# A change to a kernel

A Trainium2 kernel in raw Bass. Each change is traced through the code before it is run; then its result is given, and at the end why.

## The inputs

From the reference program:

~~~python
kernel_name = 'mk_gnn_resnorm_d2_gnn_r32_732ed7'
~~~

The reference program's inputs, by name, type and shape:

~~~text
x: float32 [50000, 128]
src: int32 [25000]
dst: int32 [25000]
edge_attr_128: float32 [25000, 128]
edge_weight1: float32 [25000, 1]
L0_gnn_W1: float32 [2, 128, 128]
L0_gnn_root1: float32 [128, 128]
L0_gnn_b1: float32 [128]
L0_gnn_W2: float32 [2, 128, 128]
L0_gnn_root2: float32 [128, 128]
L0_gnn_b2: float32 [128]
L1_gnn_u: float32 [64, 128]
L1_gnn_W1a: float32 [256, 256]
L1_gnn_b1a: float32 [256]
L1_gnn_W1b: float32 [256, 128]
L1_gnn_b1b: float32 [128]
L1_gnn_W2a: float32 [384, 256]
L1_gnn_b2a: float32 [256]
L1_gnn_W2b: float32 [256, 128]
L1_gnn_b2b: float32 [128]
~~~

## The kernel

This version passes the check below. Parts that the changes do not touch are left out, as marked.

~~~python
from contextlib import ExitStack
import concourse.bass as bass
from concourse import mybir
from concourse.bass import IndirectOffsetOnAxis
ALU = mybir.AluOpType
ACT = mybir.ActivationFunctionType
F32 = mybir.dt.float32
F32R = mybir.dt.float32r
BF16 = mybir.dt.bfloat16
I32 = mybir.dt.int32
AX = mybir.AxisListType
P = 128
D = 128
H = 256
U = 4
NODES = U * P
V = 2
EDGES = V * P
INV = D
DEST = D + 1
ROW = D + 2
# ... lines 22 to 28 left out
class Group:
    def __init__(self, i, c, count, size, rows, on=True):
        self.i, self.c, self.count, self.size, self.rows, self.on = i, c, count, size, rows, on
        self.static = isinstance(i, int)
    @property
    def number(self):
        return self.i * UNROLL + self.c
    def real(self):
        return self.on and (not self.static or 0 <= self.number < self.count)
    def last(self):
        return self.static and self.number == self.count - 1
    def back(self, n):
        return Group(self.i, self.c - n, self.count, self.size, self.rows, self.on)
    def slot(self, slots):
        return self.c % slots
    def turn(self, slots):
        return self.i * (UNROLL // slots) + self.c // slots
    def follows(self, n):
        return not self.static or self.number >= n
    def done(self, per_group):
        return self.number * per_group + per_group
# ... lines 50 to 55 left out
def build(nc, x, src, dst, edge_attr, edge_weight, W1, root1, b1, W2, root2, b2,
          u_glob, W1a, b1a, W1b, b1b, W2a, b2a, W2b, b2b, out):
    N, E = x.shape[0], src.shape[0]
# ... lines 59 to 62 left out
    NT = NODE_GROUPS * U
# ... lines 64 to 66 left out
    SUMMED = E + P
# ... lines 68 to 73 left out
    def run_steps(eng, lag, tail, step, edges=True, nodes=True):
# ... lines 75 to 84 left out
    with ctx:
        def sb(name, shape, dt=F32):
            return ctx.enter_context(nc.sbuf_tensor(name, shape, dt))
        def pb(name, shape, dt=F32):
            return ctx.enter_context(nc.psum_tensor(name, shape, dt))
        def sem(name):
            return nc.alloc_semaphore(name=name)
# ... lines 92 to 96 left out
        messages = [nc.dram_tensor(f"messages{k}", (SUMMED + N, ROW if k == 0 else D), F32).ap() for k in range(3)]
        ident = sb("ident", [P, P])
        node_iota = sb("node_iota", [P, P])
        node_iota_u = sb("node_iota_u", [P, P])
# ... lines 101 to 143 left out
        rel_all = sb("rel_all", [P, NT])
        inv_all = sb("inv_all", [P, NT])
        w1 = sb("w1", [P, 2, D])
        w2 = sb("w2", [P, 2, D])
        r1 = sb("r1", [P, D])
        r2 = sb("r2", [P, D])
        w1a = sb("w1a", [P, 2, H])
# ... lines 151 to 156 stand in the diff
        b1_col = sb("b1_col", [P, 1])
        b2_bc = sb("b2_bc", [P, D])
        b2_part = sb("b2_part", [P, 3, D], BF16)
# ... lines 160 to 172 left out
        rowsT = sb("rowsT", [P, 2, EDGES])
        part0 = sb("part0", [P, 2, V, D])
        mess1 = sb("mess1", [P, 4, V, ROW])
        mess = sb("mess", [P, 4, V, D])
        edgeT_hi, edgeT_lo = sb("edgeT_hi", [P, 2, V * EDGES], F32R), sb("edgeT_lo", [P, 2, V * EDGES], F32R)
        edge_hid = sb("edge_hid", [P, 2, 2, EDGES])
        node_in = sb("node_in", [P, 8, U, D])
        window1 = sb("window1", [P, 4, U, ROW])
        window = sb("window", [P, 4, U, D])
        onehot = sb("onehot", [P, 2, U, P])
# ... lines 183 to 188 stand in the diff
        stats = sb("stats", [P, 4, U, 6])
        mv = sb("mv", [P, 4, U, 2])
        std = sb("std", [P, 4, U])
# ... lines 192 to 194 left out
        bank = [banks[:, k, :] for k in range(8)]
        def tiles(b):
            return b[:, :].rearrange("p (u f) -> p u f", u=U)
        def at_group(t, g):
            return t[:, bass.ds(g.number, 1), :].rearrange("p a v -> p (a v)")
        def split_product(pe, h, parts, first=True, last=True):
            passes = [p for w_hi, w_lo, x_hi, x_lo in parts for p in ((w_hi, x_hi), (w_lo, x_hi), (w_hi, x_lo))]
            for k, (w, xx) in enumerate(passes):
                mm = pe.matmul(h, w, xx, start=(first and k == 0), stop=(last and k == len(passes) - 1))
            return mm
        s_gathers = sem("gathers_released")
# ... lines 206 to 213 stand in the diff
                self.s_T = sem(name + "_rows_transposed")
                self.s_xT = sem(name + "_rowsT_copied")
                self.s_mm = sem(name + "_products")
                self.s_t0 = sem(name + "_part0_ready")
                self.s_ms = sem(name + "_messages_ready")
            def gather(self, pool, g, top):
                fetch_sources(pool, g.back(-1), self.s_idx, self.s_T)
                gather_rows(pool, g, top, self.table, self.s_idx, self.s_got, self.s_T)
# ... lines 222 to 247 stand in the diff
                        act.wait_ge(self.s_ms, g.back(2).done(1))
                    act.wait_ge(self.s_mm, g.done(1))
                    for v in range(V):
                        a = act.activation(part0[:, g.slot(2), v, :], bank[1 + g.slot(2)][:, v * 2 * D:v * 2 * D + D], ACT.Copy,
                                           scale=at_group(weights, g)[:, v:v + 1])
                    a.then_inc(self.s_t0, 1)
            def mixed(self, dve, g, weights):
                if g.real():
                    if g.follows(4):
                        dve.wait_ge(self.s_put[g.slot(4)], g.back(4).landed(16, 4))
                    if self.buffer is mess1:
                        dve.tensor_copy(mess1[:, g.slot(4), :, INV:ROW], ends_all[:, bass.ds(g.number, 1), :, :].rearrange("p a v e -> p (a v) e"))
                    dve.wait_ge(self.s_t0, g.done(1))
                    for v in range(V):
                        d = dve.scalar_tensor_tensor(out=self.buffer[:, g.slot(4), v, 0:D],
# ... lines 263 to 266 left out
            def store(self, sp, g):
                store_messages(sp, g, self.out_rows, self.buffer, self.s_ms, self.s_put)
# ... lines 269 to 273 left out
        def gather_rows(pool, g, top, table, s_idx, s_got, s_T):
            if g.real():
# ... lines 276 to 281 left out
                for v in range(V):
                    pool.indirect_dma_start(erows[:, g.slot(8), v, :], None, table,
                                            IndirectOffsetOnAxis(ap=src_now[:, g.slot(8), v:v + 1], axis=0),
                                            bounds_check=top, oob_is_err=False).then_inc(s_got[g.slot(4)], 16)
        def store_messages(sp, g, out_rows, buffer, s_ms, s_put):
            if g.real():
                at = sp.snap(g.base()) if not g.static else g.base()
                sp.wait_ge(s_ms, g.done(1))
                old = (EDGES - NEW_IN_LAST) // V if g.last() else 0
                sp.dma_start(out_rows[bass.ds(at, EDGES), :].rearrange("(p v) f -> p v f", v=V)[old:P, :, :],
                             buffer[old:P, g.slot(4), :, :]).then_inc(s_put[g.slot(4)], 16)
# ... lines 293 to 297 left out
        class Programs:
            def __init__(self, sync, gpsimd, tensor, scalar, vector):
                self.sync, self.gpsimd, self.tensor, self.scalar, self.vector = sync, gpsimd, tensor, scalar, vector
# ... lines 301 to 307 left out
        def load_windows(sp, n, table, buffer, s_win, s_free, s_put):
            if n.real():
                if n.c % WINDOW_GROUPS == 0:
                    sp.load(regs, start_row[0:1, bass.ds(n.number * U, U * WINDOW_GROUPS)])
                if n.follows(4):
                    sp.wait_ge(s_free, n.back(4).done(1))
                if s_put is not None:
                    needed = [n.back(-AHEAD)] if not n.static or n.number else [n.back(-k) for k in range(AHEAD + 1)]
# ... lines 316 to 318 left out
                for t in range(U):
                    at = sp.snap(regs[(n.c % WINDOW_GROUPS) * U + t], min_val=0, max_val=SUMMED + N - P)
                    sp.dma_start(buffer[:, n.slot(4), t, :], table[bass.ds(at, P), :]).then_inc(s_win[n.slot(4)], 16)
        def four_nodes(table, at):
            return table[bass.ds(at, NODES), :].rearrange("(p u) f -> p u f", u=U)
        def tile_nodes(table, at):
            return table[bass.ds(at, NODES), :].rearrange("(u p) f -> p u f", p=P)
        def load_nodes(sp, n, table, view, s_in, s_used):
            if n.real():
                at = sp.snap(n.base()) if not n.static else n.base()
                if n.follows(4):
                    sp.wait_ge(s_used, n.back(4).done(1))
                sp.dma_start(node_in[:, n.slot(8), :, :], view(table, at)).then_inc(s_in[n.slot(4)], 16)
        def store_nodes(sp, n, table, view, buffer, s_ready, s_put):
            if n.real():
                at = sp.snap(n.base()) if not n.static else n.base()
                sp.wait_ge(s_ready, n.done(1))
# ... lines 336 to 346 stand in the diff
            for t in range(U):
                d = dve.tensor_scalar(onehot[:, n.slot(2), t, :], iota[:, :], rel_all[:, bass.ds(n.number * U + t, 1)],
                                      inv_all[:, bass.ds(n.number * U + t, 1)], ALU.is_equal, ALU.mult)
            d.then_inc(s_oh, 1)
        def spread(b, t):
            return b[:, :].rearrange("o (u t q) -> o t u q", u=U, t=U)[:, t, :, :]
        class Norm:
            def __init__(self, name, values, s_v):
                self.values, self.s_v = values, s_v
                self.s_bs = sem(name + "_stats_ready")
                self.s_mv = sem(name + "_moments_ready")
                self.s_sd = sem(name + "_deviation_ready")
                self.s_rs = sem(name + "_rstd_ready")
                self.s_nm = sem(name + "_shift_ready")
                self.s_y = sem(name + "_normed")
# ... lines 362 to 404 left out
        def sum_messages(table):
# ... lines 406 to 410 left out
            counts = window1[:, 2, 1, 0:U]
            shares = window1[:, 2, 2, 0:U]
            def node_group(number, first):
                with nc.Block() as block:
                    @block.sync
                    def _(sp):
                        sp.dma_start(edges, table[0:P, 0:D]).then_inc(s_in, 16)
                        sp.dma_start(ends, messages[0][0:P, INV:ROW]).then_inc(s_in, 16)
                        with sp.Fori(1, EDGE_TILES) as k:
                            at = sp.snap(k * P)
                            sp.wait_ge(s_mm_all, k)
                            sp.dma_start(edges, table[bass.ds(at, P), 0:D]).then_inc(s_in, 16)
                            sp.dma_start(ends, messages[0][bass.ds(at, P), INV:ROW]).then_inc(s_in, 16)
                        sp.wait_ge(s_all, 1)
                        width = table.shape[1]
                        sp.dma_start(tile_nodes(table, first + SUMMED), total[:, :, 0:width]).then_inc(s_out, 16)
                        sp.wait_ge(s_out, 16)
                    @block.tensor
                    def _(pe):
                        with pe.Fori(0, EDGE_TILES) as k:
                            pe.wait_ge(s_oh_all, k + 1)
                            for u in range(U):
                                mm = pe.matmul(bank[2 + u // 2][:, (u % 2) * 256:(u % 2) * 256 + D + 1], onehot[:, 0, u, :], edges_and_one,
# ... lines 434 to 436 left out
                    def _(dve):
                        dve.memset(window1[:, 0, 0, D:D + 1], 1.0)
                        dve.memset(total, 0.0).then_inc(s_sum, 1)
                        with dve.Fori(0, EDGE_TILES) as k:
                            dve.wait_ge(s_in, k * 32 + 32)
                            dve.tensor_tensor(rel, window1[:, 0, 1, DEST:ROW].to_broadcast([P, U]), starts[:, bass.ds(number * U, U)],
                                              ALU.subtract).then_inc(s_rl, 1)
                            dve.wait_ge(s_rl, k + 1)
                            dve.tensor_tensor(onehot[:, 0, :, :], node_iota[:, :].unsqueeze(1).to_broadcast([P, U, P]),
                                              rel.unsqueeze(2).to_broadcast([P, U, P]), ALU.is_equal).then_inc(s_oh_all, 1)
                            dve.wait_ge(s_mm_all, k + 1)
                            dve.wait_ge(s_sum, k + 1)
                            for b in range(2):
                                d = dve.tensor_tensor(window1[:, 1, 2 * b:2 * b + 2, 0:D + 1], window1[:, 1, 2 * b:2 * b + 2, 0:D + 1],
# ... lines 451 to 453 left out
                        dve.tensor_scalar(counts, window1[:, 1, :, D], 1.0, None, ALU.max).then_inc(s_sum, 1)
                        dve.tensor_tensor(window1[:, 1, :, DEST], starts[:, bass.ds(number * U, U)], node_col[:, :].to_broadcast([P, U]),
# ... lines 456 to 459 left out
                        for u in range(U):
                            dve.tensor_scalar(window1[:, 1, u, 0:D], window1[:, 1, u, 0:D], shares[:, u:u + 1], None, ALU.mult)
                        dve.memset(window1[:, 1, :, INV], 1.0).then_inc(s_all, 1)
                for s in summing:
                    nc.gpsimd.sem_clear(s)
                nc.all_engine_barrier()
            with nc.Fori(0, NODE_GROUPS - 1) as number:
                node_group(number, number * NODES)
# ... lines 468 to 474 stand in the diff
            s_T = sem("nodes1_x_transposed")
            s_hi = sem("nodes1_xT_high_ready")
            s_lo = sem("nodes1_xT_low_ready")
            s_oh = sem("nodes1_onehot_ready")
            s_ag = sem("nodes1_root_and_means")
# ... lines 480 to 488 left out
            def sync(sp, edges, nodes):
                joined = edges and nodes
                def step(g, n):
                    e.store(sp, g.back(3))
                    load_nodes(sp, n.back(-3), x, four_nodes, s_x, s_T)
                    load_windows(sp, n.back(-2), messages[0], window1, s_win, s_ag, e.s_put if joined else None)
                run_steps(sp, LAG, 0, step, edges, nodes)
                if edges:
                    all_stored(sp, e.s_put, 4)
            def gpsimd(pool, edges, nodes):
                top = pool.to_reg(N - 1)
                def step(g, n):
                    if not g.static or g.back(-2).number >= EARLY:
                        e.gather(pool, g.back(-2), top)
                    elif edges and g.back(-2).number == EARLY - 1:
                        fetch_sources(pool, g.back(-3), e.s_idx, e.s_T)
                    if n.real():
# ... lines 506 to 512 stand in the diff
                    if n.real():
                        if n.follows(1):
# ... lines 515 to 520 left out
                    if edges and g.static and g.number == 2:
                        transpose_ends(pe)
                    n1 = n.back(1)
                    if n1.real():
                        pe.wait_ge(s_lo, n1.done(1))
                        if n1.follows(2):
                            pe.wait_ge(s_x1T, n1.back(2).done(1))
                        sums = bank[4 + n1.slot(2)]
                        split_product(pe, sums[:, :], [(r1_hi[:, :], r1_lo[:, :], nodeT_hi[:, n1.slot(2), :], nodeT_lo[:, n1.slot(2), :])],
# ... lines 530 to 536 stand in the diff
                    n2 = n.back(2)
                    if n2.real():
                        pe.wait_ge(s_x1T, n2.done(1))
# ... lines 540 to 549 left out
                run_steps(pe, LAG, 2, step, edges, nodes)
            def scalar(act, edges, nodes):
                joined = edges and nodes
                def step(g, n):
                    if edges and g.static and g.number == 2:
                        act.wait_ge(s_mn, 1)
                    e.first_part(act, g.back(2), omu_mean if joined else omu_all)
                    n3 = n.back(3)
                    if n3.real():
                        if n3.follows(4):
                            act.wait_ge(s_px1[n3.slot(4)], n3.back(4).landed(16, 4))
                        act.wait_ge(s_T1, n3.done(1))
                        act.activation(x1[:, n3.slot(4), :, :], tiles(bank[6]), ACT.Copy).then_inc(s_x1, 1)
                    if n.real():
                        if n.follows(2):
                            act.wait_ge(s_ag, n.back(2).done(1))
                        act.wait_ge(s_T, n.done(1))
                        act.activation(nodeT_hi[:, n.slot(2), :], bank[3][:, :], ACT.Copy).then_inc(s_hi, 1)
                    e.copy_T(act, g)
                    n1 = n.back(1)
                    if n1.real():
                        if n1.follows(2):
                            act.wait_ge(s_r2, n1.back(2).done(1))
                        act.wait_ge(s_ag, n1.done(1))
                        act.activation(x1T[:, n1.slot(2), :], bank[4 + n1.slot(2)][:, :], ACT.Identity, bias=b1_col[:, :]).then_inc(s_x1T, 1)
                    store_nodes(act, n.back(4), x1_tab, four_nodes, x1, s_x1, s_px1)
                    store_nodes(act, n.back(4), z_tab, four_nodes, z, s_z, s_pz)
                run_steps(act, LAG, 4, step, edges, nodes)
                if nodes:
                    all_stored(act, s_px1, 4)
                    all_stored(act, s_pz, 4)
            def vector(dve, edges, nodes):
                joined = edges and nodes
                if edges:
                    edge_means(dve)
                    weights_low(dve)
                def step(g, n):
                    n3 = n.back(3)
                    if n3.real():
                        if n3.follows(4):
                            dve.wait_ge(s_pz[n3.slot(4)], n3.back(4).landed(16, 4))
# ... lines 591 to 599 stand in the diff
            signals = Signals()
            signals.e, signals.s_ag, signals.s_x1T, signals.s_x1, signals.s_z, signals.s_px1, signals.s_pz = e, s_ag, s_x1T, s_x1, s_z, s_px1, s_pz
            return Programs(sync, gpsimd, tensor, scalar, vector), signals
        def second_phase(first):
            e = ConvEdges("conv2", x1_tab, w2, messages[1], mess)
            s_x = sems("nodes2_z_loaded", 4)
            s_win = sems("nodes2_windows_loaded", 4)
            s_oh = sem("nodes2_onehot_ready")
            s_ag = sem("nodes2_means")
            s_put = sems("nodes2_y_stored", 4)
            norm = Norm("nodes2", [tiles(bank[4 + k]) for k in range(4)], s_ag)
            LAG = 8
            def sync(sp, edges, nodes):
                joined = edges and nodes
                def step(g, n):
                    e.store(sp, g.back(3))
                    load_windows(sp, n.back(-2), messages[1], window, s_win, s_ag, e.s_put if joined else None)
                run_steps(sp, LAG, 0, step, edges, nodes)
# ... lines 618 to 629 left out
            def tensor(pe, edges, nodes):
                joined = edges and nodes
                if joined:
                    finished(pe, first.e.s_xT, first.e.s_ms, first.s_x1T, first.s_x1, first.s_z)
                def step(g, n):
                    e.transposes(pe, g)
                    if n.real():
                        pe.wait_ge(s_win[n.slot(4)], n.landed(16 * U, 4))
                        pe.wait_ge(s_oh, n.done(1))
                        if n.follows(4):
                            pe.wait_ge(norm.s_y, n.back(4).done(1))
                        sums = bank[4 + n.slot(4)]
                        pe.matmul(sums[:, :], ones[:, :], b2_rows[:, :, :].rearrange("p u f -> p (u f)"), start=True, stop=False)
                        pe.wait_ge(s_x[n.slot(4)], n.landed(16, 4))
                        pe.matmul(sums[:, :], ident[:, :], node_in[:, n.slot(8), :, :].rearrange("p u f -> p (u f)"),
                                  start=False, stop=False)
                        for t in range(U):
                            mm = pe.matmul(tiles(sums)[:, t, :], onehot[:, n.slot(2), t, :], window[:, n.slot(4), t, :],
                                           start=False, stop=(t == U - 1))
                        mm.then_inc(s_ag, 1)
                    e.products(pe, g.back(1))
                run_steps(pe, LAG, 0, step, edges, nodes)
            def scalar(act, edges, nodes):
                joined = edges and nodes
                if joined:
                    finished(act, first.e.s_mm, first.e.s_ms, first.s_z)
                    all_stored(act, first.s_pz, 4)
                def step(g, n):
                    e.first_part(act, g.back(2), omu_mean if joined else omu_all)
                    norm.deviation(act, n.back(2))
                    e.copy_T(act, g)
                    norm.apply(act, n.back(3), s_put)
                    load_nodes(act, n.back(-3), z_tab, tile_nodes, s_x, s_ag)
                    store_nodes(act, n.back(4), y_tab, tile_nodes, done, norm.s_y, s_put)
                run_steps(act, LAG, 4, step, edges, nodes)
                if nodes:
                    all_stored(act, s_put, 4)
            def vector(dve, edges, nodes):
                joined = edges and nodes
                if joined:
# ... lines 670 to 676 stand in the diff
                    e.mixed(dve, g.back(2), u_mean if joined else u_all)
                    norm.scales(dve, n.back(2))
                run_steps(dve, LAG, 2, step, edges, nodes)
            signals = Signals()
            signals.e, signals.s_ag, signals.s_y, signals.s_put = e, s_ag, norm.s_y, s_put
            return Programs(sync, gpsimd, tensor, scalar, vector), signals
        def third_phase(first, second):
# ... lines 684 to 701 left out
            s_oh = sem("nodes3_onehot_ready")
            s_ag = sem("nodes3_means")
# ... lines 704 to 710 left out
            def sync(sp, edges, nodes):
                joined = edges and nodes
                def load_attr(g):
                    if g.real():
                        at = sp.snap(g.base()) if not g.static else g.base()
                        if g.follows(4):
                            sp.wait_ge(s_eT, g.back(4).done(1))
                        sp.dma_start(attr[:, g.slot(4), :, :],
                                     edge_attr[bass.ds(at, EDGES), :].rearrange("(p v) f -> p v f", v=V)).then_inc(s_at[g.slot(4)], 16)
                def step(g, n):
                    load_attr(g.back(-1))
                    store_messages(sp, g.back(4), messages[2], mess, s_ms, s_eput)
                    if joined and n.static and n.number == -3:
                        finished(sp, second.s_ag)
                        all_stored(sp, second.s_put, 4)
                    load_nodes(sp, n.back(-3), y_tab, four_nodes, s_x, s_T)
                    load_windows(sp, n.back(-2), messages[2], window, s_win, s_ag, s_eput if joined else None)
                    store_nodes(sp, n.back(5), out, four_nodes, done, norm.s_y, s_put)
                if edges:
                    load_attr(edge_group(0))
                run_steps(sp, LAG, 5, step, edges, nodes)
# ... lines 732 to 735 left out
            def gpsimd(pool, edges, nodes):
# ... lines 737 to 740 left out
                def step(g, n):
                    gather(g.back(-2))
                    if n.real():
                        pool.wait_ge(s_T, n.done(1))
                        pool.tensor_tensor(node_in[:, n.slot(8), :, :], node_in[:, n.slot(8), :, :],
                                           b2b_bc[:, :].unsqueeze(1).to_broadcast([P, U, D]), ALU.add).then_inc(s_xb, 1)
# ... lines 747 to 754 left out
            def tensor(pe, edges, nodes):
# ... lines 756 to 758 left out
                def step(g, n):
# ... lines 760 to 788 left out
                    if n.real():
                        pe.wait_ge(s_win[n.slot(4)], n.landed(16 * U, 4))
                        pe.wait_ge(s_oh, n.done(1))
# ... lines 792 to 795 left out
                        mm.then_inc(s_ag, 1)
# ... lines 797 to 805 left out
                    n1 = n.back(1)
                    if n1.real():
                        pe.wait_ge(s_al, n1.done(1))
                        k = n1.slot(2)
                        for m in range(2):
                            if n1.follows(1):
                                pe.wait_ge(s_hr, n1.number * 2 - 1 + m)
# ... lines 813 to 826 left out
            def scalar(act, edges, nodes):
# ... lines 828 to 830 left out
                def step(g, n):
                    if g.real():
                        if g.follows(2):
                            act.wait_ge(s_eH, g.back(2).done(1))
                        act.wait_ge(s_eT, g.done(1))
                        act.activation(edgeT_hi[:, g.slot(2), :], bank[0][:, :], ACT.Copy).then_inc(s_eh, 1)
                    if n.real():
                        if n.follows(2):
                            act.wait_ge(s_h, n.back(2).done(2))
                        act.wait_ge(s_T, n.done(1))
                        act.activation(nodeT_hi[:, n.slot(2), :], bank[3][:, :], ACT.Copy).then_inc(s_hi, 1)
                    norm.deviation(act, n.back(3))
                    g1 = g.back(1)
                    if g1.real():
                        if g1.follows(2):
                            act.wait_ge(s_eo, g1.back(2).done(1))
                        act.wait_ge(s_eH, g1.done(1))
                        for m in range(2):
                            a = act.activation(edge_hid[:, g1.slot(2), m, :], bank[1][:, m * EDGES:(m + 1) * EDGES], ACT.Relu, bias=b1a_col[:, m:m + 1])
                        a.then_inc(s_er, 1)
                    if n.real():
                        act.wait_ge(s_ag, n.done(1))
                        act.activation(aggT_hi[:, n.slot(2), :], bank[4][:, :], ACT.Copy).then_inc(s_ah, 1)
                    norm.apply(act, n.back(4), s_put)
                    n1 = n.back(1)
                    if n1.real():
                        if n1.follows(2):
                            act.wait_ge(s_o, n1.back(2).done(1))
                        for m in range(2):
                            act.wait_ge(s_h, n1.number * 2 + (m + 1))
                            act.activation(node_hid[:, n1.slot(2), m, :], bank[5 + m][:, :], ACT.Relu, bias=c2_col[:, m:m + 1]).then_inc(s_hr, 1)
                run_steps(act, LAG, 4, step, edges, nodes)
            def vector(dve, edges, nodes):
# ... lines 864 to 868 left out
                def step(g, n):
                    if n.real():
                        make_weighted_onehot(dve, n, node_iota_u, s_oh, s_ag)
                    if g.real():
# ... lines 873 to 875 left out
                        dve.tensor_tensor(edgeT_lo[:, g.slot(2), :], bank[0][:, :], edgeT_hi[:, g.slot(2), :], ALU.subtract).then_inc(s_el, 1)
                    if n.real():
# ... lines 878 to 880 left out
                        dve.tensor_tensor(nodeT_lo[:, n.slot(2), :], bank[3][:, :], nodeT_hi[:, n.slot(2), :], ALU.subtract).then_inc(s_lo, 1)
# ... lines 882 to 889 left out
                    if n.real():
                        dve.wait_ge(s_ah, n.done(1))
                        dve.tensor_tensor(aggT_lo[:, n.slot(2), :], bank[4][:, :], aggT_hi[:, n.slot(2), :], ALU.subtract).then_inc(s_al, 1)
                    g2 = g.back(2)
                    if g2.real():
# ... lines 895 to 897 left out
                        dve.tensor_tensor(mess[:, g2.slot(4), :, :], bank[2][:, 0:EDGES].rearrange("p (v f) -> p v f", v=V),
                                          b1b_bc[:, :].unsqueeze(1).to_broadcast([P, V, D]), ALU.add).then_inc(s_ms, 1)
# ... lines 900 to 914 left out
        s_whi = sem("weights_high_ready")
# ... lines 916 to 924 left out
        with nc.Block() as block:
            @block.sync
            def _(sp):
                sp.wait_ge(s_fill, 2)
                full = dst[EDGES - HALO:EDGES - HALO + 1]
                rows_of = bass.AP(full.tensor, full.offset, [[EDGES, FULL - 1], [1, SPAN]])
# ... lines 931 to 938 left out
                for k, m in enumerate(messages):
                    sp.dma_start(m[E:E + P, :], pad_rows[:, 0:m.shape[1]]).then_inc(s_padst, 16)
                sp.wait_ge(s_padst, 16 * len(messages))
            @block.scalar
            def _(act):
                act.wait_ge(s_src, 32)
                for t, w in ((w1[:, :, :], W1.rearrange("k d o -> d k o")), (r1[:, :], root1), (r2[:, :], root2),
# ... lines 946 to 957 left out
                by_tile = bank[2][:, 0:2 * V * G].rearrange("p (a v g) -> p a v g", a=2, v=V)
                act.wait_ge(s_sa, 1)
                act.activation(u_all[:, :, :].rearrange("p g v -> p v g"), by_tile[:, 1, :, :], ACT.Copy)
# ... lines 961 to 966 stand in the diff
            @block.gpsimd
            def _(pool):
                pool.memset(dst_i[:, 0:HALO], -1).then_inc(s_fill, 1)
                pool.memset(dst_i[:, SPAN - HALO:SPAN], LATE_NODE).then_inc(s_fill, 1)
                pool.memset(ident[:, :], 0.0).then_inc(s_c0, 1)
                pool.iota(starts[:, 0:NT - U], [[P, NT - U]], base=0, channel_multiplier=0, allow_small_or_imprecise_dtypes=True)
                pool.iota(starts[:, NT - U:NT], [[P, U]], base=FIRST_LAST, channel_multiplier=0, allow_small_or_imprecise_dtypes=True)
                pool.iota(starts[:, NT:BOUNDS], [[P, U]], base=(NT - U) * P, channel_multiplier=0, allow_small_or_imprecise_dtypes=True)
                pool.iota(row_dst[:, EDGES:EDGES + 1], [[1, 1]], base=0, channel_multiplier=EDGES, allow_small_or_imprecise_dtypes=True).then_inc(s_c0, 1)
# ... lines 976 to 980 left out
                pool.iota(limit[:, 0:FULL - AHEAD], [[EDGES, FULL - AHEAD]], base=EDGES * (1 + AHEAD) - P, channel_multiplier=0,
                          allow_small_or_imprecise_dtypes=True)
                pool.memset(limit[:, FULL - AHEAD:G], float(SUMMED))
                pool.iota(node_iota[:, :], [[1, P]], base=0, channel_multiplier=0, allow_small_or_imprecise_dtypes=True)
                pool.iota(node_iota_u[:, :].rearrange("p (u q) -> p u q", u=U), [[1, U], [U, P // U]], base=0, channel_multiplier=0,
                          allow_small_or_imprecise_dtypes=True)
                pool.iota(node_col[:, :], [[1, 1]], base=0, channel_multiplier=1, allow_small_or_imprecise_dtypes=True).then_inc(s_c1, 1)
# ... lines 988 to 1023 left out
            def _(dve):
# ... lines 1025 to 1045 left out
                dve.scalar_tensor_tensor(out=chosen[:, :], in0=starts[0:G, :], scalar=heads[:, 0:1], in1=beyond[:, :],
                                         op0=ALU.is_gt, op1=ALU.subtract).then_inc(s_op, 1)
# ... lines 1048 to 1051 left out
                dve.tensor_tensor(same[:, :], dst_f[:, 1:SPAN], dst_f[:, 0:SPAN - 1], ALU.is_equal).then_inc(s_st, 1)
                dve.tensor_tensor(falls[:, :], dst_f[:, 1:SPAN], dst_f[:, 0:SPAN - 1], ALU.is_lt).then_inc(s_st, 1)
                dve.wait_ge(s_pr, ROWS_READ)
                dve.tensor_tensor(under[:, :, :], banks[0:BP, 3:3 + U, 0:EDGES], bound_col[:, :].unsqueeze(2).to_broadcast([BP, U, EDGES]),
# ... lines 1056 to 1072 left out
                dve.tensor_tensor(over[:, :], first_row[:, U - 1:NT:U], limit[:, :], ALU.subtract).then_inc(s_st, 1)
                dve.tensor_tensor(tile_edges[:, 0:NT - 1], first_row[:, 1:NT], first_row[:, 0:NT - 1], ALU.subtract).then_inc(s_st, 1)
                dve.tensor_scalar(tile_edges[:, NT - 1:NT], first_row[:, NT - 1:NT], -1.0, float(E), ALU.mult, ALU.add).then_inc(s_st, 1)
                dve.wait_ge(s_st, 13)
                dve.tensor_tensor(tile_edges[:, NT - U - 1:NT - U], first_row[:, NT:NT + 1], first_row[:, NT - U - 1:NT - U],
                                  ALU.subtract).then_inc(s_st, 1)
# ... lines 1079 to 1090 left out
                dve.scalar_tensor_tensor(out=summed_row[:, :], in0=starts[0:1, 0:NT], scalar=float(SUMMED), in1=first_row[:, 0:NT],
                                         op0=ALU.add, op1=ALU.subtract).then_inc(s_st, 1)
                dve.wait_ge(s_st, 22)
                dve.tensor_copy(general_flag[:, :], general[:, :])
                dve.scalar_tensor_tensor(out=start_row[:, 0:NT], in0=summed_row[:, :], scalar=general[:, :], in1=first_row[:, 0:NT],
                                         op0=ALU.mult, op1=ALU.add)
        def edge_means(dve):
            dve.tensor_tensor_scan(run_b[:, ::-1], same[:, ::-1], ones_row[:, :], 1.0, ALU.mult, ALU.add).then_inc(s_st, 1)
            dve.wait_ge(s_st, 23)
            dve.scalar_tensor_tensor(out=edge_count[:, :], in0=run_f[:, HALO - 1:HALO - 1 + EDGES], scalar=-1.0,
                                     in1=run_b[:, HALO:HALO + EDGES], op0=ALU.add, op1=ALU.add).then_inc(s_st, 1)
            dve.wait_ge(s_st, 24)
            dve.reciprocal(edge_inv[:, :], edge_count[:, :]).then_inc(s_op, 1)
            dve.wait_ge(s_pr, ENDS_T)
            dve.wait_ge(s_ll, 1)
            inv_by_tile = bank[3][:, 0:V * G].rearrange("p (v g) -> p v g", v=V)
            for mean, plain in ((u_mean, u_all), (omu_mean, omu_all)):
                dve.tensor_tensor(mean[:, :, :].rearrange("p g v -> p v g"), plain[:, :, :].rearrange("p g v -> p v g"),
                                  inv_by_tile, ALU.mult)
            dve.tensor_copy(ends_all[:, :, :, :].rearrange("p g v a -> p a v g"),
                            bank[3][:, 0:2 * V * G].rearrange("p (a v g) -> p a v g", a=2, v=V)).then_inc(s_mn, 1)
            dve.wait_ge(s_mn, 1)
        def transpose_ends(pe):
            pe.wait_ge(s_op, INVERSE_READY)
            for v in range(V):
                pe.transpose(bank[3][:, v * G:(v + 1) * G], edge_inv[:, v:EDGES:V], ident[0:G, 0:G])
                mm = pe.transpose(bank[3][:, (V + v) * G:(V + v + 1) * G], dst_f[:, HALO + v:HALO + EDGES:V], ident[0:G, 0:G])
# ... lines 1118 to 1123 stand in the diff
            dve.tensor_copy(b2_part[:, 0, :], b2_bc[:, :]).then_inc(s_b2, 1)
            dve.wait_ge(s_b2, 1)
            dve.tensor_tensor(b2_left[:, 0, :], b2_bc[:, :], b2_part[:, 0, :], ALU.subtract).then_inc(s_b2, 1)
            dve.wait_ge(s_b2, 2)
            dve.tensor_copy(b2_part[:, 1, :], b2_left[:, 0, :]).then_inc(s_b2, 1)
            dve.wait_ge(s_b2, 3)
            dve.tensor_tensor(b2_left[:, 1, :], b2_left[:, 0, :], b2_part[:, 1, :], ALU.subtract).then_inc(s_b2, 1)
            dve.wait_ge(s_b2, 4)
            dve.tensor_copy(b2_part[:, 2, :], b2_left[:, 1, :]).then_inc(s_b2, 1)
            dve.wait_ge(s_b2, 5)
            for k in range(3):
                dve.tensor_copy(b2_rows[32 * k:32 * k + 1, :, :], b2_part[32 * k:32 * k + 1, k, :].unsqueeze(1).to_broadcast([1, U, D]))
            dve.wait_ge(s_pr, GLOB_PRODUCT)
            dve.tensor_tensor(c2_col[:, :], bank[5][:, 0:2], b2a_col[:, :], ALU.add)
# ... lines 1138 to 1155 left out
        with nc.If(flag > 0):
            for programs, table in ((first, messages[0]), (second, messages[1]), (third, messages[2])):
                alone(programs, True, False)
                sum_messages(table)
# ... lines 1160 to 1206 left out
~~~

## The check

Each version is built for the chip and then run in the instruction-level simulator with its race detector on. The run must end, and the outputs must be finite and agree with the reference within bounds. A version can fail by a data race, a semaphore race, a deadlock, NaN or inf, wrong values, a read of memory that it has not written, or a refusal by the build. The simulator fills memory that was never written with NaN and refuses most reads of bytes that still belong to an earlier tile.

## Change 1, to the kernel above

~~~diff
--- before.py
+++ after.py
@@ -151,6 +151,7 @@
         w1b = sb("w1b", [P, 2, D])
         w2a = sb("w2a", [P, 3, H])
         w2b = sb("w2b", [P, 2, D])
+        w1_hi, w1_lo = sb("w1_hi", [P, 2, D], F32R), sb("w1_lo", [P, 2, D], F32R)
         r1_hi, r1_lo = sb("r1_hi", [P, D], F32R), sb("r1_lo", [P, D], F32R)
         w1a_hi, w1a_lo = sb("w1a_hi", [P, 2, H], F32R), sb("w1a_lo", [P, 2, H], F32R)
         w2a_hi, w2a_lo = sb("w2a_hi", [P, 2, H], F32R), sb("w2a_lo", [P, 2, H], F32R)
@@ -183,6 +184,9 @@
         nodeT_hi, nodeT_lo = sb("nodeT_hi", [P, 2, NODES], F32R), sb("nodeT_lo", [P, 2, NODES], F32R)
         aggT_hi, aggT_lo = sb("aggT_hi", [P, 2, NODES], F32R), sb("aggT_lo", [P, 2, NODES], F32R)
         x1T = sb("x1T", [P, 2, NODES])
+        rowsT_hi, rowsT_lo = edgeT_hi[:, :, 0:EDGES], edgeT_hi[:, :, EDGES:2 * EDGES]
+        onehot_r = edgeT_lo[:, :, :].rearrange("p k (u q) -> p k u q", u=U)
+        window_hi, window_lo = [t[:, :, :].rearrange("p k (u f) -> p k u f", u=U) for t in (aggT_hi, aggT_lo)]
         node_hid = sb("node_hid", [P, 2, 2, NODES])
         val = sb("val", [P, 4, U, D])
         done = sb("done", [P, 4, U, D])
@@ -206,8 +210,10 @@
         s_mn = sem("edge_means_ready")
         s_aggregations = sem("aggregations_released")
         class ConvEdges:
-            def __init__(self, name, table, w, out_rows, buffer):
+            def __init__(self, name, table, w, out_rows, buffer, w_hi=None, w_lo=None):
                 self.table, self.w, self.out_rows, self.buffer = table, w, out_rows, buffer
+                self.w_hi, self.w_lo = w_hi, w_lo
+                self.s_xL = sem(name + "_rowsT_low_ready") if w_hi is not None else None
                 self.s_idx = sem(name + "_sources_ready")
                 self.s_got = sems(name + "_rows_gathered", 4)
                 self.s_put = sems(name + "_messages_stored", 4)
@@ -222,26 +228,40 @@
             def transposes(self, pe, g):
                 if g.real():
                     if g.follows(1):
-                        pe.wait_ge(self.s_xT, g.back(1).done(1))
+                        pe.wait_ge(self.s_xT if self.w_hi is None else self.s_xL, g.back(1).done(1))
                     pe.wait_ge(self.s_got[g.slot(4)], g.landed(16 * V, 4))
                     for v in range(V):
                         mm = pe.transpose(bank[0][:, v * P:(v + 1) * P], erows[:, g.slot(8), v, :], ident[:, :])
                     mm.then_inc(self.s_T, 1)
             def products(self, pe, g):
                 if g.real():
-                    pe.wait_ge(self.s_xT, g.done(1))
+                    pe.wait_ge(self.s_xT if self.w_hi is None else self.s_xL, g.done(1))
                     if g.follows(2):
                         pe.wait_ge(self.s_ms, g.back(2).done(1))
                     for v in range(V):
-                        mm = pe.matmul(bank[1 + g.slot(2)][:, v * 2 * D:(v + 1) * 2 * D], rowsT[:, g.slot(2), v * P:(v + 1) * P],
-                                       self.w[:, :, :].rearrange("p k o -> p (k o)"), start=True, stop=True)
+                        both = bank[1 + g.slot(2)][:, v * 2 * D:(v + 1) * 2 * D]
+                        if self.w_hi is None:
+                            mm = pe.matmul(both, rowsT[:, g.slot(2), v * P:(v + 1) * P],
+                                           self.w[:, :, :].rearrange("p k o -> p (k o)"), start=True, stop=True)
+                        else:
+                            mm = split_product(pe, both, [(rowsT_hi[:, g.slot(2), v * P:(v + 1) * P], rowsT_lo[:, g.slot(2), v * P:(v + 1) * P],
+                                                           self.w_hi[:, :, :].rearrange("p k o -> p (k o)"),
+                                                           self.w_lo[:, :, :].rearrange("p k o -> p (k o)"))])
                     mm.then_inc(self.s_mm, 1)
             def copy_T(self, act, g):
                 if g.real():
                     if g.follows(2):
                         act.wait_ge(self.s_mm, g.back(2).done(1))
                     act.wait_ge(self.s_T, g.done(1))
-                    act.activation(rowsT[:, g.slot(2), :], bank[0][:, 0:EDGES], ACT.Copy).then_inc(self.s_xT, 1)
+                    act.activation((rowsT if self.w_hi is None else rowsT_hi)[:, g.slot(2), :], bank[0][:, 0:EDGES],
+                                   ACT.Copy).then_inc(self.s_xT, 1)
+            def low_T(self, dve, g):
+                if g.real():
+                    if g.follows(2):
+                        dve.wait_ge(self.s_mm, g.back(2).done(1))
+                    dve.wait_ge(self.s_xT, g.done(1))
+                    dve.tensor_tensor(rowsT_lo[:, g.slot(2), :], bank[0][:, 0:EDGES], rowsT_hi[:, g.slot(2), :],
+                                      ALU.subtract).then_inc(self.s_xL, 1)
             def first_part(self, act, g, weights):
                 if g.real():
                     if g.follows(2):
@@ -336,11 +356,11 @@
                 if n.last():
                     sp.wait_ge(s_put[n.back(1).slot(4)], n.back(1).landed(16, 4))
                 sp.dma_start(view(table, at), buffer[:, n.slot(4), :, :]).then_inc(s_put[n.slot(4)], 16)
-        def make_onehot(dve, n, iota, s_oh, s_ag):
+        def make_onehot(dve, n, iota, s_ag, out):
             if n.follows(2):
                 dve.wait_ge(s_ag, n.back(2).done(1))
-            dve.tensor_tensor(onehot[:, n.slot(2), :, :], iota[:, :].unsqueeze(1).to_broadcast([P, U, P]),
-                              rel_all[:, bass.ds(n.number * U, U)].unsqueeze(2).to_broadcast([P, U, P]), ALU.is_equal).then_inc(s_oh, 1)
+            return dve.tensor_tensor(out[:, n.slot(2), :, :], iota[:, :].unsqueeze(1).to_broadcast([P, U, P]),
+                              rel_all[:, bass.ds(n.number * U, U)].unsqueeze(2).to_broadcast([P, U, P]), ALU.is_equal)
         def make_weighted_onehot(dve, n, iota, s_oh, s_ag):
             if n.follows(2):
                 dve.wait_ge(s_ag, n.back(2).done(1))
@@ -468,7 +488,7 @@
             node_group(NODE_GROUPS - 1, FIRST_LAST)
         EARLY = 8
         def first_phase():
-            e = ConvEdges("conv1", x, w1, messages[0], mess1)
+            e = ConvEdges("conv1", x, w1, messages[0], mess1, w1_hi, w1_lo)
             s_x = sems("nodes1_x_loaded", 4)
             s_win = sems("nodes1_windows_loaded", 4)
             s_dr = sem("nodes1_ends_ready")
@@ -506,7 +526,10 @@
                         pool.wait_ge(s_win[n.slot(4)], n.landed(16 * U, 4))
                         pool.tensor_tensor(rel_all[:, bass.ds(n.number * U, U)], window1[:, n.slot(4), :, DEST],
                                            starts[:, bass.ds(n.number * U, U)], ALU.subtract)
-                        pool.tensor_copy(inv_all[:, bass.ds(n.number * U, U)], window1[:, n.slot(4), :, INV]).then_inc(s_dr, 1)
+                        pool.tensor_copy(inv_all[:, bass.ds(n.number * U, U)], window1[:, n.slot(4), :, INV])
+                        if n.follows(2):
+                            pool.wait_ge(s_ag, n.back(2).done(1))
+                        pool.tensor_copy(window_hi[:, n.slot(2), :, :], window1[:, n.slot(4), :, 0:D]).then_inc(s_dr, 1)
                 run_steps(pool, LAG, 0, step, edges, nodes)
             def tensor(pe, edges, nodes):
                 def step(g, n):
@@ -530,7 +553,8 @@
                                       last=False)
                         pe.wait_ge(s_oh, n1.done(1))
                         for t in range(U):
-                            mm = pe.matmul(spread(sums, t), window1[:, n1.slot(4), t, 0:D], onehot[:, n1.slot(2), t, :],
+                            pe.matmul(spread(sums, t), window_hi[:, n1.slot(2), t, :], onehot_r[:, n1.slot(2), t, :], start=False, stop=False)
+                            mm = pe.matmul(spread(sums, t), window_lo[:, n1.slot(2), t, :], onehot_r[:, n1.slot(2), t, :],
                                            start=False, stop=(t == U - 1))
                         mm.then_inc(s_ag, 1)
                     e.products(pe, g.back(1))
@@ -591,9 +615,12 @@
                         dve.wait_ge(s_r2, n3.done(1))
                         dve.tensor_tensor(z[:, n3.slot(4), :, :], tiles(bank[7]), node_in[:, n3.slot(8), :, :], ALU.add).then_inc(s_z, 1)
                     e.mixed(dve, g.back(2), u_mean if joined else u_all)
+                    e.low_T(dve, g)
                     if n.real():
                         dve.wait_ge(s_dr, n.done(1))
-                        make_onehot(dve, n, node_iota_u, s_oh, s_ag)
+                        make_onehot(dve, n, node_iota_u, s_ag, onehot_r)
+                        dve.tensor_tensor(window_lo[:, n.slot(2), :, :], window1[:, n.slot(4), :, 0:D], window_hi[:, n.slot(2), :, :],
+                                          ALU.subtract).then_inc(s_oh, 1)
                         dve.wait_ge(s_hi, n.done(1))
                         dve.tensor_tensor(nodeT_lo[:, n.slot(2), :], bank[3][:, :], nodeT_hi[:, n.slot(2), :], ALU.subtract).then_inc(s_lo, 1)
                 run_steps(dve, LAG, 3, step, edges, nodes)
@@ -670,7 +697,7 @@
                     finished(dve, first.s_ag)
                 def step(g, n):
                     if n.real():
-                        make_onehot(dve, n, node_iota, s_oh, s_ag)
+                        make_onehot(dve, n, node_iota, s_ag, onehot).then_inc(s_oh, 1)
                     n1 = n.back(1)
                     if n1.real():
                         norm.moments(dve, n1)
@@ -961,6 +988,7 @@
                 act.activation(omu_all[:, :, :].rearrange("p g v -> p v g"), by_tile[:, 1, :, :], ACT.Copy,
                                scale=-1.0, bias=1.0).then_inc(s_ll, 1)
                 act.wait_ge(s_w, 16 * WEIGHTS)
+                act.activation(w1_hi[:, :, :], w1[:, :, :], ACT.Copy)
                 act.activation(r1_hi[:, :], r1[:, :], ACT.Copy)
                 act.activation(w1a_hi[:, :, :], w1a[:, :, :], ACT.Copy)
                 act.activation(w2a_hi[:, :, :], w2a[:, 0:2, :], ACT.Copy).then_inc(s_whi, 1)
@@ -1118,6 +1146,7 @@
             mm.then_inc(s_pr, 1)
         def weights_low(dve):
             dve.wait_ge(s_whi, 1)
+            dve.tensor_tensor(w1_lo[:, :, :], w1[:, :, :], w1_hi[:, :, :], ALU.subtract)
             dve.tensor_tensor(r1_lo[:, :], r1[:, :], r1_hi[:, :], ALU.subtract)
             dve.tensor_tensor(w1a_lo[:, :, :], w1a[:, :, :], w1a_hi[:, :, :], ALU.subtract)
             dve.tensor_tensor(w2a_lo[:, :, :], w2a[:, 0:2, :], w2a_hi[:, :, :], ALU.subtract)
~~~

### Trace

1. The hunks in order.
 - 151: adds `w1_hi`, `w1_lo`, F32R [128, 2, 128], 1 KiB per partition each.
 - 183: views. `rowsT_hi`/`rowsT_lo` on `edgeT_hi`, `onehot_r` on `edgeT_lo`, `window_hi`/`window_lo` on `aggT_hi`/`aggT_lo`.
 - 206: `ConvEdges` takes split weights and gains `s_xL`.
 - 222: PE `transposes` and `products` wait on `s_xL`. Products become three F32R passes. `copy_T` writes `rowsT_hi`. A new DVE step `low_T` reads bank 0.
 - 336: `make_onehot` takes `out` and returns the instruction.
 - 468: conv1 gets `w1_hi, w1_lo`.
 - 506: Pool waits on `s_ag` and copies `window_hi`; `s_dr` moves to that copy.
 - 530: aggregation uses two F32R matmuls per tile.
 - 591: DVE calls `low_T` before the node work, and `s_oh` moves to the `window_lo` subtract.
 - 670: the second phase attaches `s_oh` outside the helper.
 - 961, 1118: ACT makes `w1_hi`; DVE makes `w1_lo`.

2. Shapes of the views. EDGES = 256, so `edgeT_hi` is [128, 2, 512]. The halves 0:256 and 256:512 do not overlap. `onehot_r` is 4 x 128 = 512 and fits. The window views are 4 x 128 = 512 of NODES = 512. No view leaves its tensor. The added space is 2 KiB per partition; the total cannot be formed from the printed lines.

3. Who writes `w1_hi` and `w1_lo`? ACT writes `w1_hi` after `act.wait_ge(s_w, 16 * WEIGHTS)`. The increment of `s_whi` sits on a later activation of the same strict FIFO queue. DVE waits `s_whi` >= 1 and then subtracts. PE reads both only after `s_xL`, which DVE increments after `weights_low`. The bytes exist before the read.

4. Is bank 0 shared unsafely between ACT, DVE and PE? For group g: PE transposes and increments `s_T`; ACT copies and increments `s_xT`; DVE waits `self.s_xT, g.done(1)`, subtracts and increments `s_xL`. PE's transposes of g+1 wait `s_xL` >= g+1. ACT's copy of g+1 needs `s_T` of g+1, behind that wait. At most one engine is in bank 0 at a time. Closed.

5. Are the three accumulating passes right? Each v gives `start` on its first pass only, in columns 0:256 or 256:512. The second v's start clears has-written bits of the whole bank, but v = 0 has finished by then and the Trainium skill's PSUM page states that only bits are cleared, not data. The values stay.

6. Slot reuse in the node part. For n = 2, Pool waits `s_ag` >= 1 before writing `window_hi` slot 0, DVE waits the same in `make_onehot`, and PE's `s_ag` follows its reads. DVE's read of `window_hi` for n = 0 precedes `s_oh`, which PE awaits before `s_ag`. The `window1` slots are released by `s_ag` of n-4, behind the same chain. Closed.

7. Aliases in later phases. The second phase has `finished(act, first.e.s_mm, ...)` on ACT and `finished(dve, first.s_ag)` on DVE before the third phase overwrites `edgeT_hi` and `edgeT_lo`. `aggT_hi` is written in the third phase after its own `s_ag`, which comes later on PE, where matmuls complete in program order. Closed on the printed lines.

8. The new dependence of PE on DVE must also hold at the start. Before the change, PE's transposes and products of conv1 waited on `s_xT`, incremented by ACT. Now they need `s_xL`, whose only increment is in `low_T` on DVE. When does DVE reach `low_T` of group 0? `vector` begins with:
 `if edges: edge_means(dve); weights_low(dve)`
 and only then runs `step`. So all of `edge_means` must finish before `s_xL` can become 1.

9. What does `edge_means` wait for? It runs the scan, the count and the reciprocal (`s_op` incremented), then `dve.wait_ge(s_pr, ENDS_T)`, and then reads `bank[3][:, 0:V * G]`. Those bank 3 columns are written by `transpose_ends(pe)`, which ends in `mm.then_inc(s_pr, 1)`. The value of `ENDS_T` is in left-out lines, but its wait guards exactly that result.

10. Where does PE issue `transpose_ends`? In the first phase's tensor step:
 `if edges and g.static and g.number == 2: transpose_ends(pe)`.
 Running PE by hand:
 - Step g = 0: transposes of group 0; `follows(1)` is false, so no `s_xL` wait. `s_T` = 1.
 - ACT step 0: `copy_T` of 0, `s_xT` = 1.
 - Step g = 1: transposes of group 1 have `follows(1)` true and wait `s_xL` >= 1.
 - Even if the call position in the left-out lines differed, `e.products(pe, g.back(1))` in step 1 handles group 0 and waits `s_xL` >= 1, shown in print.
 PE therefore cannot pass step 1, and `transpose_ends` sits in step 2.

11. Could something else break the ring? PE step 1 waits for `s_xL` = 1. DVE increments it only in `low_T(0)`, behind `edge_means`. `edge_means` waits for `s_pr` at ENDS_T, from PE step 2. Each engine executes its own stream in order, so neither moves. ACT does not increment `s_xL`. ACT itself reaches `act.wait_ge(s_mn, 1)` at group 2 and also stops, since `s_mn` comes from the end of `edge_means`. Under the old code, PE steps 1 and 2 needed only `s_xT` from ACT, which came without DVE, so that ring was absent. The products of group 0 only needed the messages semaphore from `follows(2)` on, which is not met before group 2's products in step 3.

12. Steady state, briefly: at step k, `low_T(g)` needs ACT `copy_T(g)`, which needs PE's step k transposes, which need DVE's step k-1. No ring arises there; the fault is confined to the start-up.

13. Weighing. Slots, banks, aliases and weights close. The start-up ring PE step 1 -> `s_xL` -> DVE after `edge_means` -> `s_pr` -> PE step 2 holds on every schedule, and comes before any output. The forecast is a deadlock.

Verdict before the run: it deadlocks (chance of passing: 4 in 100).

### Result

The version deadlocked.

~~~text
DeadlockException: Deadlock detected!
simulate(): machine quiescent with 7 timeline(s) still parked — deadlock:
  Core 0: PE waits for DVE, DVE waits for PE.
  The program has branches, so an instruction said to be still to come may never run.
  Core 0: PE is stuck at I-23081 (EventSemaphore, just before kernel.py:234): conv1_rowsT_low_ready (Sem110) is 0 and must be >= 1. DVE I-30500 (TensorTensor, kernel.py:263) would add 1, but comes 18 instructions after I-30474, where DVE is stuck; 33 more instructions would add to it.
  Core 0: DVE is stuck at I-30474 (EventSemaphore, just before kernel.py:1136): order_products (Sem247) is 6 and must be >= 7. PE I-23099 (Matmult, kernel.py:1145) would add 1, but comes 15 instructions after I-23081, where PE is stuck.
  Core 0: PL is stuck at I-21691 (TensorCopy, kernel.py:293): conv1_rows_transposed (Sem120) is 1 and must be >= 2. PE I-23083 (Matmult, kernel.py:234) would add 1, but comes 2 instructions after I-23081, where PE is stuck; 32 more instructions would add to it.
  Core 0: SP is stuck at I-17609 (DMACopy, kernel.py:311): conv1_messages_ready (Sem124) is 0 and must be >= 1. DVE I-30506 (TensorScalarPtr, kernel.py:282) would add 1, but comes 22 instructions after I-30474, where DVE is stuck; 33 more instructions would add to it.
  Core 0: ACT is stuck at I-27645 (Activation, kernel.py:256): conv1_rows_transposed (Sem120) is 1 and must be >= 2. PE I-23083 (Matmult, kernel.py:234) would add 1, but comes 2 instructions after I-23081, where PE is stuck; 32 more instructions would add to it.
~~~

## Trying a fix

Step 11 of the trace found this ring: PE at I-23081 needs `conv1_rowsT_low_ready` >= 1 and has 0, while DVE at I-30474 needs `order_products` >= 7 and has 6. The missing increment is PE's I-23099 in `transpose_ends`. It must be issued before group 1 waits.

~~~diff
--- before.py
+++ after.py
@@ -542,5 +542,5 @@
                         mm.then_inc(s_T, 1)
                     e.transposes(pe, g)
-                    if edges and g.static and g.number == 2:
+                    if edges and g.static and g.number == 0:
                         transpose_ends(pe)
                     n1 = n.back(1)
~~~

At step 0 PE waits only for `INVERSE_READY`, which DVE raises before its `ENDS_T` wait, so DVE can leave `edge_means` and reach `low_T` of group 0. Later steps form no ring. Bank 3 is now written two steps earlier; DVE's printed reads precede the reciprocal, but a left-out reader on ACT or a left-out step order could still object. Numerical bounds under F32R are untested, since the deadlock hid them. Success is likely. Chance of passing: 84 in 100.

The patched version passed the check.

The patched version passed in the simulator (it was not run on a chip); that confirms the cure but shows no general safety for bank 3. PE now waits for the reciprocal before group 0's products. "It must be issued before group 1 waits" is too strong: `edge_means` could follow group 1's `low_T`. "PE waits only for `INVERSE_READY`" omits `s_got`. The try also passes over the waits in `weights_low`, which stand before `low_T` too: the value of `GLOB_PRODUCT` is not printed, and only the run shows that its wait is met. `edge_means` reads bank 3 after the reciprocal, guarded by `ENDS_T`.

## Why change 1 failed

The rule follows from the code and the message: when each of two in-order streams waits for an increment that the other issues only later, neither moves. Before the change PE waited for `s_xT`, which ACT raised without DVE, so the `edge_means` prologue could wait for PE. A chip would hang too. The Trainium skill's page on debugging hangs names unsatisfiable semaphore waits as a cause.

The trace in hindsight. The forecast was right, with the real ring. Steps 8 to 11 decided it, and the message confirms both halves.

Step 11 is false in "ACT itself reaches `act.wait_ge(s_mn, 1)` at group 2 and also stops": ACT stopped earlier, in `copy_T` of group 1. Its sentence "PE steps 1 and 2 needed only `s_xT` from ACT" is also too strong: the transposes wait for the gathers through `s_got`, and `transpose_ends` in step 2 waits `pe.wait_ge(s_op, INVERSE_READY)`, which depends on DVE's reciprocal. DVE issues that reciprocal ahead of its `ENDS_T` wait, so the old code still had no ring.

The value of `ENDS_T` was left out of the print; the message supplies it, which settles step 9's doubt. Step 7 rested partly on left-out lines for the phase order and the helper `finished`. The first run stopped before it could test slots, banks or aliases. The patched version keeps those parts of the change and passed, so the run bears out steps 4 to 7 for the inputs checked, and no second fault showed behind the deadlock.

To carry over. When a wait moves from a semaphore raised by one engine to one raised by another, trace the new producer's prologue before its first increment, and check that no wait there needs, directly or through other engines, an instruction that the waiting engine issues only after its own wait.
